# A change to a kernel

A Trainium2 kernel in raw Bass. Each change is traced through the code before it is run; then its result is given, and at the end why.

## The inputs

From the reference program:

~~~python
kernel_name = 'mk_gnn_resnorm_d2_gnn_r8_ac1039'
_drawn_inputs = setup_inputs
def setup_inputs(seed: int=0):
    np.random.seed(seed)
    _w = jnp.asarray
    def _rec_inputs():
        import jax
        import jax.numpy as jnp
        _gk = jax.random.key(seed)
        x = -0.0009044 + 1 * jax.random.normal(jax.random.fold_in(_gk, 1), (12500, 32), jnp.float32)
        src = jax.random.randint(jax.random.fold_in(_gk, 2), (400000,), 0, 12500, jnp.int32)
        dst = jax.random.randint(jax.random.fold_in(_gk, 3), (400000,), 0, 12500, jnp.int32)
        _o = jnp.argsort(dst, stable=True)
        src = src[_o]
        dst = dst[_o]
        edge_attr_32 = -9.77346e-05 + 0.999888 * jax.random.normal(jax.random.fold_in(_gk, 12), (400000, 32), jnp.float32)
        return (x, src, dst, edge_attr_32)
    x, src, dst, edge_attr_32 = _rec_inputs()
    def _L0_gnn_setup():
        import jax, jax.numpy as jnp
        import numpy as np
        N_NODES = 6250
        N_EDGES = 200000
        D_FEAT = 32
        key = jax.random.key(seed)
        k1, k2, k3, k4 = jax.random.split(key, 4)
        node_feat = jax.random.normal(k1, (N_NODES, D_FEAT), dtype=jnp.float32)
        edge_feat = jax.random.normal(k2, (N_EDGES, D_FEAT), dtype=jnp.float32)
        eps = jnp.zeros((1,), dtype=jnp.float32)
        src = jax.random.randint(k3, (N_EDGES,), 0, N_NODES, dtype=jnp.int64)
        dst = jax.random.randint(k4, (N_EDGES,), 0, N_NODES, dtype=jnp.int64)
        return {'node_feat': node_feat, 'edge_feat': edge_feat, 'eps': eps, 'src': src, 'dst': dst}
    _L0_gnn_all = _L0_gnn_setup()
    _L0_gnn_in = {k: v for k, v in _L0_gnn_all.items() if k in ('eps',)}
    del _L0_gnn_all
    def _L1_gnn_setup():
        import jax, jax.numpy as jnp
        import numpy as np
        N_NODES = 12500
        key = jax.random.key(seed)
        k1, k2, k3 = jax.random.split(key, 3)
        node_f = jax.random.normal(k1, (N_NODES, 32), dtype=jnp.float32)
        src = jax.random.randint(k2, (200000,), 0, N_NODES, dtype=jnp.int64)
        dst = jax.random.randint(k3, (200000,), 0, N_NODES, dtype=jnp.int64)
        return {'node_f': node_f, 'src': src, 'dst': dst}
    _L1_gnn_all = _L1_gnn_setup()
    _L1_gnn_in = {k: v for k, v in _L1_gnn_all.items() if k in ()}
    del _L1_gnn_all
    return {'x': x, 'src': src, 'dst': dst, 'edge_attr_32': edge_attr_32, 'L0_gnn_eps': _L0_gnn_in['eps']}
def setup_inputs(seed=0):
    import zlib
    import numpy as np
    out = dict(_drawn_inputs(seed))
    spreads = {}
    factors = {}
    for name, (base, spread) in spreads.items():
        noise = np.random.default_rng([zlib.crc32(name.encode()), seed]).standard_normal(out[name].shape)
        drawn = base * np.exp(spread * noise) if base else spread * noise
        out[name] = jnp.asarray(drawn.astype(out[name].dtype))
    for name, factor in factors.items():
        out[name] = (out[name] * factor).astype(out[name].dtype)
    return out
~~~

## The kernel

This version passes the check below. Parts that the changes do not touch are left out, as marked.

~~~python
import concourse.bass as bass
from concourse import mybir
from contextlib import ExitStack
F32, BF16, F16, I32, U32 = mybir.dt.float32, mybir.dt.bfloat16, mybir.dt.float16, mybir.dt.int32, mybir.dt.uint32
ALU = mybir.AluOpType
ACT = mybir.ActivationFunctionType
AX = mybir.AxisListType
P = 128
PARTS = 3
SPAN = 7
LN_EPS = 1e-5
ROUND = 12582912.0
def build(nc, x, src, dst, edge, eps, out, table, x1):
    N, D = x.shape
    E = src.shape[0]
    J = 25
    GE = P * J
    G = E // GE
    W = P
    C = -(-N // P)
    DE = D + 1
    D3 = PARTS * D
    TAIL = N - (P - 1) * C
    JG = 8
    JA = 16
    BANDS = [(0, P - 16), (P - 16, P - 1)]
    NC = 93
    CE0 = E - NC * GE
    NG = CE0 // (JG * P)
    KEYS = C * SPAN
    HK = KEYS // 2
    CH = 5
    CC, CS = C // 2, CH * SPAN
    HB = J // CH - 1
    BT, LT = HB * CH, CH
    HT = [13, J - 13]
    HS = [n * SPAN for n in HT]
# ... lines 38 to 41 left out
    with ExitStack() as ctx:
        def allocators(stack):
            return (lambda name, shape, dt=F32: stack.enter_context(nc.sbuf_tensor(name, shape, dt)),
                    lambda name: stack.enter_context(nc.psum_tensor(name, [P, 512], F32)))
        sb, pb = allocators(ctx)
        def sem(name):
            return ctx.enter_context(nc.semaphore(name))
# ... lines 49 to 54 left out
        ident = sb("ident", [P, P])
        fold = sb("fold", [D3, D])
# ... lines 57 to 64 left out
        eps_t = sb("eps_t", [P, 1])
        ln_eps = sb("ln_eps", [P, 1])
        acc = sb("acc", [D3, P * C + W])
        r_out = sb("r_out", [P, C])
        r_in = sb("r_in", [P, C])
        x_parts = sb("x_parts", [P, C, D3], BF16)
# ... lines 71 to 80 left out
        s_x = sem("s_x")
        s_prep = sem("s_prep")
        s_in = [sem(f"s_in{k}") for k in range(2)]
        s_mark = sem("s_mark")
# ... lines 85 to 91 stand in the diff
                self.s, self.n = s, 0
            def __call__(self, ins):
# ... lines 94 to 100 stand in the diff
            return ap.unsqueeze(1).to_broadcast([P, n, P])
        def load_indices(sp, g, n, src_d, dst_d, base_d, s):
            e0, ne = g * (n * P), n * P
            sp.dma_start(src_d, src[bass.ds(e0, ne)].rearrange("(p j) -> p j", p=P)).then_inc(s, 16)
# ... lines 105 to 107 left out
        def load_edges(sp, g, edge_d, s):
            e0 = g * GE
            sp.dma_start(edge_d.rearrange("p j d -> p (j d)"),
                         edge[bass.ds(e0, GE), :].rearrange("(p j) d -> p (j d)", p=P)).then_inc(s, 16)
        def gathers(gp, j0, j1, nodes, rows_d, src_d, s):
            for j in range(j0, j1):
                gp.indirect_dma_start(
# ... lines 115 to 122 stand in the diff
            def _(gp):
                gp.iota(iota_i[:, :], [[1, P]], base=0, channel_multiplier=0).then_inc(s_const, 1)
                gp.iota(col_i[:, :], [[0, 1]], base=0, channel_multiplier=1).then_inc(s_const, 1)
                gp.iota(keys_i, [[1, KEYS]], base=0, channel_multiplier=0).then_inc(s_const, 1)
            @block.vector
# ... lines 128 to 133 stand in the diff
                V(ve.tensor_copy(key_iota, keys_i))
                V(ve.tensor_copy(iota[:, :], iota_i[:, :]))
                V(ve.tensor_copy(iota_ps, iota_i[:, :]))
                V(ve.tensor_copy(col[:, :], col_i[:, :]))
# ... lines 138 to 173 left out
                src_t = sb("src_t", [P, 2, J], I32)
                dst_t = sb("dst_t", [P, 2, J], I32)
                base_t = sb("base_t", [P, 2, 1], I32)
                edge_t = sb("edge_t", [P, 2, J, D])
                rows = sb("rows", [P, 2, J, D])
                msg = sb("msg", [P, J, DE])
                rel = sb("rel", [P, J])
# ... lines 181 to 183 left out
                dst_hot = sb("dst_hot", [P, J, W])
# ... lines 185 to 198 left out
                first = sb("first", [J, NC])
# ... lines 200 to 212 left out
                z_rows = [[sem(f"z_rows{k}{piece}") for piece in "ab"] for k in range(2)]
# ... lines 214 to 389 left out
                    def _(gp):
                        for h in range(2):
                            gp.iota(pick_i[:, h, :], [[1, max(HT)], [0, SPAN]], base=h * HT[0], channel_multiplier=0).then_inc(s_const, 1)
                        def step(g, slot, use, building):
                            if starts(g):
                                gp.wait_ge(s_in[slot], (use + 1) * 64)
                                gp.sem_inc(s_mark, 1)
                                for piece, (j0, j1) in enumerate(HALVES):
                                    gathers(gp, j0, j1, x[:, :], rows[:, slot, :, :], src_t[:, slot, :], z_rows[slot][piece])
                        turns(gp, step)
# ... lines 400 to 434 left out
                            def sums(j0, j1):
                                for j in range(j0, j1):
                                    last = te.matmul(agg[:, :], msg[:, j, :], dst_hot[:, j, :], start=(j == 0), stop=(j == J - 1))
                                return last
# ... lines 439 to 484 left out
        def layer_1():
# ... lines 486 to 495 left out
            def within(k, lo, hi):
                return not isinstance(k, int) or lo <= k <= hi
            def up_to(k, most):
                return min(k, most) if isinstance(k, int) else k
            with ExitStack() as own:
                sb, pb = allocators(own)
                src_t = sb("src_1", [P, 2, JG], I32)
                dst_t = sb("dst_1", [P, 2, JG], I32)
                rows = sb("rows_1", [P, 2, JG, D3], BF16)
                rel = sb("rel_1", [P, JG])
                dst_hot = sb("dst_hot_1", [P, JG, W], BF16)
                hi_g = sb("hi_g1", [P, 2, LT])
                key_g = sb("key_g1", [P, 2, LT])
                hi_hot = sb("hi_hot_1", [P, 2, LT, P], BF16)
                key_hot = sb("key_hot_1", [P, 2, LT, KEYS], BF16)
# ... lines 511 to 521 stand in the diff
                l_rows = [sem(f"l_rows{k}") for k in range(2)]
                l_load = [[sem(f"l_load{k}{h}") for h in range(2)] for k in range(2)]
# ... lines 524 to 526 left out
                l_chunk = sem("l_chunk")
                l_place = sem("l_place")
# ... lines 529 to 534 stand in the diff
                l_put = sem("l_put")
                l_counts = sem("l_counts")
                l_prod = sem("l_prod")
                with nc.Block() as block:
                    @block.sync
                    def _(sp):
                        def step(k, slot, use):
                            for h in range(2):
                                if within(k, 2, NC - 1):
                                    sp.wait_ge(l_half, k * 2 + (h - 3))
                                sp.dma_start(counts[:, slot, h, 0:HB, :, :].rearrange("p q c d -> p (q c d)"),
                                             stash[h][bass.ds(k, 1), :, :].squeeze(0)).then_inc(l_load[slot][h], 16)
                        each(sp, step, NC - 1)
                    @block.gpsimd
                    def _(gp):
                        def step(k, slot, use):
                            gp.wait_ge(l_src, k + 1)
                            gp.sem_inc(s_mark, 1)
                            if within(k, 2, NG):
                                gp.wait_ge(l_sum, k - 1)
                                gp.sem_inc(s_mark, 1)
                            gathers(gp, 0, JG, table[:, :], rows[:, slot, :, :], src_t[:, slot, :], l_rows[slot])
                        each(gp, step, NG - 1)
                    @block.vector
                    def _(ve):
                        ve.sem_inc(l_moved, 1)
                        def step(k, slot, use):
# ... lines 562 to 571 left out
                            if building:
# ... lines 573 to 575 left out
                                if within(k, 2, NC - 1):
                                    ve.wait_ge(l_built, k * LT - LT)
                                ve.tensor_tensor(hi_hot[:, slot, :, :], tiles_of(iota_ps, LT), last_dim(hi_g[:, slot, :], P), ALU.is_equal)
                                for t in range(LT):
                                    last = ve.tensor_scalar(key_hot[:, slot, t, :], key_iota, key_g[:, slot, t:t + 1], None, ALU.is_equal)
# ... lines 581 to 591 stand in the diff
                                ve.tensor_tensor(dst_hot[:, :, :], tiles_of(iota_ps, JG), last_dim(rel_all[:, bass.ds(k, 1), :].squeeze(1), W),
                                                 ALU.is_equal).then_inc(l_hot, 1)
                            if placing:
# ... lines 595 to 597 left out
                                for h in range(2):
                                    last = ve.tensor_copy(slots[0:HS[h], h, :], slot_ps[0:HS[h], h * D:(h + 1) * D])
                                last.then_inc(l_place, 1)
                                first = ve.value_load(first_i[0:1, bass.ds(k - 2, 1)], min_val=0, max_val=N - 1)
                                ve.wait_ge(l_put, k - 1)
# ... lines 603 to 612 stand in the diff
                                    sc.wait_ge(l_slot, k - 1)
                                sc.activation(prod[:, :], applied[:, :], ACT.Copy).then_inc(l_prod, 1)
                            if within(k + 1, 0, NC - 1):
                                built_counts(sc, k + 1, 1 - slot)
                        def built_counts(sc, k, slot):
                            for t in range(LT):
                                sc.wait_ge(l_built, k * LT + (t + 1))
                                sc.activation(counts[:, slot, :, HB, :, t * SPAN:(t + 1) * SPAN],
                                              built[(slot * LT + t) % 2][:, :, 0:HK].rearrange("p h (c d) -> p h c d", d=SPAN), ACT.Copy).then_inc(l_counts, 1)
                        built_counts(sc, 0, 0)
                        each(sc, step, LAST)
                    @block.tensor
                    def _(te):
                        def step(k, slot, use):
                            other = 1 - slot
                            gathered = within(k, 1, NG)
                            building = within(k, 0, NC - 1)
                            applying = within(k, 1, NC)
                            placing = within(k, 2, NC + 1)
                            def build(t):
# ... lines 633 to 642 left out
                            def sum_rows():
# ... lines 644 to 647 left out
                                if within(k, 2, NG):
                                    te.wait_ge(l_added, k - 1)
# ... lines 650 to 655 stand in the diff
                                if c0 == 0:
                                    te.wait_ge(l_counts, up_to(k, NC) * LT)
                                    if within(k, 2, NC):
# ... lines 659 to 675 left out
                            def put_slots():
# ... lines 677 to 679 left out
                                for h in range(2):
                                    last = te.matmul(put, slots[0:HS[h], h, :], place_hot[0:HS[h], h, :], start=(h == 0), stop=(h == 1))
# ... lines 682 to 687 stand in the diff
                            apply(CC // 2, CC)
                            build(2)
                            apply(CC, CC + CC // 2)
                            build(3)
                            put_slots()
# ... lines 693 to 699 stand in the diff
            src_t, dst_t, rows, rel, dst_hot, agg = buffers
            v0 = V.n
            g_in, g_rows, g_v, g_a, g_pe = (sem(f"g_{what}{layer}") for what in ("in", "rows", "v", "a", "pe"))
# ... lines 703 to 705 left out
            with nc.Block() as block:
# ... lines 707 to 713 left out
                def _(sp):
                    with when_lost(sp):
                        with sp.Fori(0, groups) as g:
                            sp.wait_ge(g_v, g * VT + 1)
                            load_indices(sp, g, n, src_t[:, 0, 0:n], dst_t[:, 0, 0:n], None, g_in)
                            if layer == 0:
                                load_edges(sp, g, edge_t[:, 0, :, :], g_in)
                @block.gpsimd
                def _(gp):
                    with when_lost(gp):
                        with gp.Fori(0, groups) as g:
                            gp.wait_ge(g_in, (g + 1) * IN)
                            gp.sem_inc(s_mark, 1)
                            gathers(gp, 0, n, nodes, rows[:, 0, :, :], src_t[:, 0, :], g_rows)
# ... lines 728 to 734 stand in the diff
                            ve.tensor_copy(rel[:, 0:n], dst_t[:, 0, 0:n]).then_inc(g_v, 1)
                            if layer == 0:
                                ve.wait_ge(g_rows, (g + 1) * (16 * n))
                                ve.tensor_tensor(edge_t[:, 0, :, :], edge_t[:, 0, :, :], rows[:, 0, :, :], ALU.add).then_inc(g_v, 1)
# ... lines 739 to 749 left out
                    def _(sc):
                        with when_lost(sc):
                            with sc.Fori(0, groups) as g:
                                sc.wait_ge(g_v, g * VT + 3)
                                sc.activation(msg[:, :, 0:D], edge_t[:, 0, :, :], ACT.Relu).then_inc(g_a, 1)
                @block.tensor
                def _(te):
                    with when_lost(te):
                        with te.Fori(0, groups) as g:
                            if layer == 0:
                                te.wait_ge(g_a, g + 1)
                            else:
                                te.wait_ge(g_rows, (g + 1) * (16 * n))
                            te.sem_inc(s_mark, 1)
# ... lines 764 to 918 stand in the diff
    import concourse.bacc as _bacc
# ... lines 920 to 923 left out
    for name in _INS:
        a = _np.ascontiguousarray(inputs[name])
        arrays[f"in_{name}"] = a
        args.append(nc.dram_tensor(f"in_{name}", a.shape, _mybir.dt.from_np(a.dtype), kind="ExternalInput").ap())
# ... lines 928 to 930 left out
    table = nc.dram_tensor("table", (padded, PARTS * d), _mybir.dt.bfloat16, kind="Internal").ap()
    x1 = nc.dram_tensor("x1", (padded, d), _mybir.dt.float32, kind="Internal").ap()
# ... lines 933 to 935 left out
~~~

## The check

Each version is built for the chip and then run in the instruction-level simulator with its race detector on. The run must end, and the outputs must be finite and agree with the reference within bounds. A version can fail by a data race, a semaphore race, a deadlock, NaN or inf, wrong values, a read of memory that it has not written, or a refusal by the build. The simulator fills memory that was never written with NaN and refuses most reads of bytes that still belong to an earlier tile.

## Change 1, to the kernel above

~~~diff
--- before.py
+++ after.py
@@ -85,7 +85,6 @@
         s_v = sem("s_v")
         s_a = sem("s_a")
         s_pe = sem("s_pe")
-        s_gp = sem("s_gp")
         s_out = sem("s_out")
         class Tally:
             def __init__(self, s):
@@ -94,7 +93,7 @@
                 ins.then_inc(self.s, 1)
                 self.n += 1
                 return self.n
-        V, A, PE, GP = Tally(s_v), Tally(s_a), Tally(s_pe), Tally(s_gp)
+        V, A, PE = Tally(s_v), Tally(s_a), Tally(s_pe)
         def last_dim(ap, n):
             return ap.unsqueeze(2).to_broadcast([ap.shape[0], ap.shape[1], n])
         def tiles_of(ap, n):
@@ -115,8 +114,9 @@
                     rows_d[:, j, :], None, nodes,
                     bass.IndirectOffsetOnAxis(ap=src_d[:, j:j + 1].bitcast(U32), axis=0),
                 ).then_inc(s, 16)
-        first_layer = ctx.enter_context(ExitStack())
-        x_0 = first_layer.enter_context(nc.sbuf_tensor("x_0", [P, C, D], F32))
+        x_0 = sb("x_0", [P, C, D])
+        rstd = sb("rstd", [P, C])
+        zeros = sb("zeros", [P, 1])
         keys_i = hi_all[:, :, :].rearrange("p j g -> p (j g)")[:, 0:KEYS].bitcast(I32)
         with nc.Block() as block:
             @block.gpsimd
@@ -128,6 +128,7 @@
             def _(ve):
                 V(ve.memset(zero_bf[:, :], 0.0))
                 V(ve.memset(ones[:, :], 1.0))
+                V(ve.memset(zeros[:, :], 0.0))
                 V(ve.memset(ones_row[:, :], 1.0))
                 V(ve.memset(ln_eps[:, :], LN_EPS))
                 ve.wait_ge(s_const, 3)
@@ -511,11 +512,13 @@
                 half = CC * J * SPAN
                 counts = sb("counts", [P, 2, 2, half + 1], BF16)[:, :, :, 0:half].rearrange("p s h (q c d) -> p s h q c d", c=CC, d=CS)
                 prod = sb("prod", [D3, J * SPAN])
+                agg_sb = sb("agg_sb", [D3, W])
                 slots = sb("slots", [max(HS), 2, D])
                 place_hot = sb("place_hot", [max(HS), 2, W])
                 built = [own.enter_context(nc.psum_tensor(f"built_1{k}", [P, 2, 512], F32)) for k in range(2)]
                 applied = pb("applied")[0:D3, 0:J * SPAN]
-                agg = pb("agg_1")[0:D3, 0:W]
+                agg_bank = pb("agg_1")
+                agg, folded = agg_bank[0:D3, 0:W], agg_bank[0:D, W:2 * W]
                 small = pb("small")
                 slot_ps = small[0:max(HS), 0:2 * D]
                 put = small[0:D, 2 * D:2 * D + W]
@@ -529,6 +532,11 @@
                 l_added = sem("l_added")
                 l_moved = sem("l_moved")
                 l_sum = sem("l_sum")
+                l_copied = sem("l_copied")
+                l_folded = sem("l_folded")
+                l_clear = sem("l_clear")
+                l_root = sem("l_root")
+                l_rin = sem("l_rin")
                 l_built = sem("l_built")
                 l_half = sem("l_half")
                 l_slot = sem("l_slot")
@@ -581,11 +589,13 @@
                                 last.then_inc(l_chunk, 1)
                             if adding:
                                 base = ve.value_load(first_g[0:1, bass.ds(k - 1, 1)], min_val=0, max_val=N - 1)
-                                ve.wait_ge(l_sum, k)
+                                ve.wait_ge(l_folded, k)
+                                if isinstance(k, int) and k == 1:
+                                    ve.wait_ge(l_clear, 1)
                                 if within(k, 2, NG):
                                     ve.wait_ge(l_moved, up_to(k - 1, NC + 1))
-                                window = acc[:, bass.ds(base, W)]
-                                ve.tensor_tensor(window, window, agg[:, :], ALU.add).then_inc(l_added, 1)
+                                window = acc[0:D, bass.ds(base, W)]
+                                ve.tensor_tensor(window, window, folded, ALU.add).then_inc(l_added, 1)
                                 if within(k, 1, NG - 2):
                                     next_sources(k + 1, other)
                             if hot:
@@ -603,10 +613,23 @@
                                 ve.wait_ge(l_added, up_to(k, NG))
                                 window = acc[0:D, bass.ds(first, W)]
                                 ve.tensor_tensor(window, window, put, ALU.add).then_inc(l_moved, 1)
+                            if isinstance(k, int) and k == NC:
+                                ve.tensor_tensor(x_0[:, :, :], x_0[:, :, :], wide(rstd, 0, C), ALU.mult).then_inc(l_rin, 1)
+                                ve.wait_ge(l_root, 1)
+                                ve.reciprocal(r_in[:, :], r_in[:, :]).then_inc(l_rin, 1)
                         each(ve, step, LAST)
                     @block.scalar
                     def _(sc):
                         def step(k, slot, use):
+                            if isinstance(k, int) and k == 0:
+                                sc.activation(acc[0:D, :], zeros[0:D, 0:1].to_broadcast([D, P * C + W]), ACT.Copy).then_inc(l_clear, 1)
+                            if isinstance(k, int) and k == NC:
+                                sc.activation(r_in[:, :], r_in[:, :], ACT.Sqrt).then_inc(l_root, 1)
+                            if within(k, 1, NG):
+                                sc.wait_ge(l_sum, k)
+                                if within(k, 2, NG):
+                                    sc.wait_ge(l_folded, k - 1)
+                                sc.activation(agg_sb[:, :], agg, ACT.Copy).then_inc(l_copied, 1)
                             if within(k, 1, NC):
                                 sc.wait_ge(l_half, k * 2)
                                 if within(k, 2, NC):
@@ -650,6 +673,11 @@
                                 for j in range(JG):
                                     last = te.matmul(agg[:, :], rows[:, other, j, :], dst_hot[:, j, :], start=(j == 0), stop=(j == JG - 1))
                                 last.then_inc(l_sum, 1)
+                            def fold_rows():
+                                if not gathered:
+                                    return
+                                te.wait_ge(l_copied, k)
+                                te.matmul(folded, fold[:, :], agg_sb[:, :], start=True, stop=True).then_inc(l_folded, 1)
                             def apply(c0, c1):
                                 if not applying:
                                     return
@@ -682,6 +710,7 @@
                                 last.then_inc(l_put, 1)
                             sum_rows()
                             apply(0, CC // 2)
+                            fold_rows()
                             fold_slots()
                             build(0)
                             build(1)
@@ -693,7 +722,7 @@
                             apply(CC + CC // 2, C)
                             build(4)
                         each(te, step, LAST)
-                general_sums(1, table[:, :], CH, D3, (src_t, dst_t, rows, rel, dst_hot, agg), None, None)
+                general_sums(1, table[:, :], CH, D, (src_t, dst_t, rows, rel, dst_hot, agg), None, None)
         def general_sums(layer, nodes, n, M, buffers, edge_t, msg):
             groups = E // (n * P)
             assert groups * n * P == E
@@ -728,7 +757,7 @@
                 @block.vector
                 def _(ve):
                     with when_lost(ve):
-                        ve.memset(acc[:, :], 0.0).then_inc(g_v, 1)
+                        ve.memset(acc[0:M, :], 0.0).then_inc(g_v, 1)
                         with ve.Fori(0, groups) as g:
                             v = g * VT + 1
                             ve.wait_ge(g_in, (g + 1) * IN)
@@ -764,155 +793,243 @@
                             with te.Fori(0, C) as w:
                                 te.wait_ge(g_v, g * VT + w * 3 + (B + 2))
                                 for j in range(n):
-                                    lhs = msg[:, j, :] if layer == 0 else rows[:, 0, j, :]
-                                    last = te.matmul(agg[0:M, :], lhs, dst_hot[:, j, :], start=(j == 0), stop=(j == n - 1))
+                                    parts = [msg[:, j, :]] if layer == 0 else [rows[:, 0, j, m * D:(m + 1) * D] for m in range(PARTS)]
+                                    for m, part in enumerate(parts):
+                                        last = te.matmul(agg[0:M, :], part, dst_hot[:, j, :], start=(j + m == 0), stop=(j == n - 1 and m == len(parts) - 1))
                                 last.then_inc(g_pe, 1)
-        def in_steps(steps, loaded):
-            tallies = {"vector": V, "scalar": A, "tensor": PE, "gpsimd": GP}
-            done, ahead = dict(loaded), {engine: t.n for engine, t in tallies.items()}
-            for engine, name, _, _ in steps:
-                if engine in tallies:
-                    ahead[engine] += 1
-                    done[name] = (tallies[engine].s, ahead[engine])
-            with nc.Block() as block:
-                for engine, register in (("vector", block.vector), ("scalar", block.scalar),
-                                         ("tensor", block.tensor), ("gpsimd", block.gpsimd), ("sync", block.sync)):
-                    mine = [step for step in steps if step[0] == engine]
-                    if not mine:
-                        continue
-                    @register
-                    def _(eng, mine=mine, engine=engine):
-                        for _, name, after, issue in mine:
-                            for a in after:
-                                eng.wait_ge(*done[a])
-                            if engine in tallies:
-                                tallies[engine](issue(eng))
-                            else:
-                                issue(eng)
-        def finish(layer, x_n):
-            K, TC = (DE, 14) if layer == 0 else (D3, 5)
-            rounds = [(c, min(TC, C - c)) for c in range(0, C, TC)]
-            CUT = -(-len(rounds) // 2)
+        TC = 14
+        FR = [(c, min(TC, C - c)) for c in range(0, C, TC)]
+        CUT = 4
+        PART = [(0, CUT * TC), (CUT * TC, C)]
+        def wide(ap, c0, c1):
+            return ap[:, c0:c1].unsqueeze(2).to_broadcast([P, c1 - c0, D])
+        def finish_0():
             with ExitStack() as own:
                 sb, pb = allocators(own)
-                y = sb(f"y{layer}", [P, C, D])
-                sq = sb(f"sq{layer}", [P, C, D])
-                stat = sb(f"stat{layer}", [P, C])
-                var = sb(f"var{layer}", [P, C])
-                rstd = sb(f"rstd{layer}", [P, C])
-                scale = sb(f"scale{layer}", [P, C])
-                turn = [pb(f"turn{layer}{k}") for k in range(4)]
-                steps, loaded = [], {}
-                def add(engine, name, after, issue):
-                    steps.append((engine, name, after, issue))
-                def turned(te, k):
-                    c0, n = rounds[k]
-                    for t in range(n):
-                        c = c0 + t
-                        last = te.transpose(turn[k % 4][:, t * K:(t + 1) * K], acc[0:K, c:c + (P - 1) * C + 1:C], ident[0:K, 0:K])
-                    return last
-                def round_steps(k):
-                    c0, n = rounds[k]
-                    bank = turn[k % 4][:, 0:n * K]
-                    y_k, x_k, r_k = y[:, c0:c0 + n, :], x_n[:, c0:c0 + n, :], r_in[:, c0:c0 + n]
-                    if layer == 0:
-                        bank = bank.rearrange("p (t m) -> p t m", m=K)
-                        return [("vector", f"y {k}", [f"turned {k}", "eps"], lambda ve: ve.scalar_tensor_tensor(
-                                    y_k, x_k, eps_t[:, 0:1], bank[:, :, 0:D], ALU.mult, ALU.add)),
-                                ("vector", f"used {k}", [], lambda ve: ve.tensor_scalar(r_k, bank[:, :, D], 1.0, None, ALU.max))]
-                    return [("vector", f"used {k}", [f"turned {k}"], lambda ve: ve.tensor_reduce(
-                                y_k, bank.rearrange("p (t a f) -> p t f a", a=PARTS, f=D), AX.X, ALU.add))]
-                for k in range(len(rounds)):
-                    add("tensor", f"turned {k}", [f"used {k - 4}"] if k >= 4 else [], lambda te, k=k: turned(te, k))
-                cut = rounds[CUT][0]
-                parts = [(0, cut, CUT - 1), (cut, C, len(rounds) - 1)]
-                queues = []
-                for h, (c0, c1, last_round) in enumerate(parts):
-                    def wide(ap, c0=c0, c1=c1):
-                        return ap[:, c0:c1].unsqueeze(2).to_broadcast([P, c1 - c0, D])
-                    def of(t, c0=c0, c1=c1):
-                        return t[:, c0:c1, 0:D]
-                    def cols(t, c0=c0, c1=c1):
-                        return t[:, c0:c1]
-                    q = []
-                    def step(engine, name, after, issue, h=h, q=q):
-                        q.append((engine, f"{name} {'ab'[h]}", [f"{a} {'ab'[h]}" if isinstance(a, str) else f"{a[0]}" for a in after], issue))
-                    for k in range(h * CUT, last_round + 1):
-                        q.extend(round_steps(k))
-                    last_sums = (f"used {last_round}",)
-                    if layer == 0:
-                        step("vector", "out", [], lambda ve, cols=cols: ve.tensor_scalar(cols(r_out), cols(hist), 1.0, None, ALU.max))
-                        step("scalar", "root out", ["out"], lambda sc, cols=cols: sc.activation(cols(r_out), cols(r_out), ACT.Sqrt))
-                        step("scalar", "root in", [last_sums], lambda sc, cols=cols: sc.activation(cols(r_in), cols(r_in), ACT.Sqrt))
-                    else:
-                        step("vector", "normed", [last_sums], lambda ve, of=of, wide=wide: ve.tensor_tensor(of(y), of(y), wide(r_in), ALU.mult))
-                        step("vector", "y", ["normed", ("x_n",)], lambda ve, of=of: ve.tensor_tensor(of(y), of(y), of(x_n), ALU.add))
-                    step("vector", "total", [last_sums] if layer == 0 else ["y"], lambda ve, of=of, cols=cols: ve.tensor_reduce(cols(stat), of(y), AX.X, ALU.add))
-                    step("vector", "mean", ["total"], lambda ve, cols=cols: ve.tensor_scalar(cols(stat), cols(stat), 1.0 / D, None, ALU.mult))
-                    step("vector", "centred", ["mean"], lambda ve, of=of, wide=wide: ve.tensor_tensor(of(y), of(y), wide(stat), ALU.subtract))
-                    step("scalar", "squares", ["centred"], lambda sc, of=of: sc.activation(of(sq), of(y), ACT.Square))
-                    step("vector", "var", ["squares"], lambda ve, of=of, cols=cols: ve.tensor_reduce(cols(var), of(sq), AX.X, ALU.add))
-                    step("scalar", "deviation", ["var"], lambda sc, cols=cols: sc.activation(
-                        cols(rstd), cols(var), ACT.Sqrt, bias=ln_eps[:, 0:1], scale=1.0 / D))
-                    step("vector", "rstd", ["deviation"], lambda ve, cols=cols: ve.reciprocal(cols(rstd), cols(rstd)))
-                    if layer == 0:
-                        step("vector", "r_out", ["root out"], lambda ve, cols=cols: ve.reciprocal(cols(r_out), cols(r_out)))
-                        step("vector", "r_in", ["root in"], lambda ve, cols=cols: ve.reciprocal(cols(r_in), cols(r_in)))
-                        step("vector", "scale", ["rstd", "r_out"], lambda ve, cols=cols: ve.tensor_tensor(cols(scale), cols(rstd), cols(r_out), ALU.mult))
-                        step("vector", "left 0", ["scale"], lambda ve, of=of, wide=wide: ve.tensor_tensor(of(sq), of(y), wide(scale), ALU.mult))
-                        for n in range(PARTS):
-                            def cut(c0=c0, c1=c1, n=n):
-                                return x_parts[:, c0:c1, n * D:(n + 1) * D]
-                            step("scalar", f"part {n}", [f"left {n}"], lambda sc, of=of, cut=cut: sc.activation(cut(), of(sq), ACT.Copy))
-                            if n < PARTS - 1:
-                                step("vector", f"left {n + 1}", [f"part {n}"], lambda ve, of=of, cut=cut: ve.tensor_tensor(of(sq), of(sq), cut(), ALU.subtract))
-                        step("sync", "table", [f"part {PARTS - 1}"], lambda sp, c0=c0, c1=c1: sp.dma_start(
-                            table.rearrange("(p c) d -> p (c d)", c=C)[:, c0 * D3:c1 * D3], x_parts[:, c0:c1, :].rearrange("p c d -> p (c d)")).then_inc(s_out, 16))
-                    step("vector", "output", ["rstd"], lambda ve, of=of, wide=wide: ve.tensor_tensor(of(x_n), of(y), wide(rstd), ALU.mult))
-                    if layer == 0:
-                        step("sync", "kept", ["output"], lambda sp, c0=c0, c1=c1: sp.dma_start(
-                            x1.rearrange("(p c) d -> p (c d)", c=C)[:, c0 * D:c1 * D], x_n[:, c0:c1, :].rearrange("p c d -> p (c d)")).then_inc(s_out, 16))
-                    else:
-                        for n, (p0, p1) in enumerate(BANDS):
-                            step("sync", f"stored {n}", ["output"] if n == 0 else [], lambda sp, c0=c0, c1=c1, p0=p0, p1=p1: sp.dma_start(
-                                out[p0 * C:p1 * C, :].rearrange("(p c) d -> p (c d)", c=C)[:, c0 * D:c1 * D],
-                                x_n[p0:p1, c0:c1, :].rearrange("p c d -> p (c d)")).then_inc(s_out, 16))
-                        if c0 < TAIL:
-                            step("sync", "last stored", [], lambda sp, c0=c0, c1=min(c1, TAIL): sp.dma_start(
-                                out[(P - 1) * C + c0:(P - 1) * C + c1, :].rearrange("(p c) d -> p (c d)", p=1),
-                                x_n[P - 1:P, c0:c1, :].rearrange("p c d -> p (c d)")).then_inc(s_out, 16))
-                    queues.append(q)
-                if layer == 0:
-                    def ready(ve):
+                y = x_0
+                sq = sb("sq0", [P, C, D])
+                stat = sb("stat0", [P, C])
+                var = sb("var0", [P, C])
+                scale = sb("scale0", [P, C])
+                turn = [pb(f"turn0{k}") for k in range(4)]
+                f_turn = sem("f_turn")
+                f_used = sem("f_used")
+                f_eps = sem("f_eps")
+                f_degree = sem("f_degree")
+                f_root = sem("f_root")
+                f_stat = sem("f_stat")
+                f_centred = sem("f_centred")
+                f_squares = sem("f_squares")
+                f_var = sem("f_var")
+                f_dev = sem("f_dev")
+                f_scale = sem("f_scale")
+                f_left = sem("f_left")
+                f_part = sem("f_part")
+                f_table = sem("f_table")
+                def part_of(h, n):
+                    c0, c1 = PART[h]
+                    return x_parts[:, c0:c1, n * D:(n + 1) * D]
+                with nc.Block() as block:
+                    @block.tensor
+                    def _(te):
+                        for k, (c0, n) in enumerate(FR):
+                            if k >= 4:
+                                te.wait_ge(f_used, k - 3)
+                            for t in range(n):
+                                last = te.transpose(turn[k % 4][:, t * DE:(t + 1) * DE], acc[0:DE, c0 + t:c0 + t + (P - 1) * C + 1:C], ident[0:DE, 0:DE])
+                            last.then_inc(f_turn, 1)
+                    @block.vector
+                    def _(ve):
+                        def sums(k):
+                            c0, n = FR[k]
+                            bank = turn[k % 4][:, 0:n * DE].rearrange("p (t m) -> p t m", m=DE)
+                            ve.wait_ge(f_turn, k + 1)
+                            ve.scalar_tensor_tensor(y[:, c0:c0 + n, :], x_0[:, c0:c0 + n, :], eps_t[:, 0:1], bank[:, :, 0:D], ALU.mult, ALU.add)
+                            ve.tensor_scalar(r_in[:, c0:c0 + n], bank[:, :, D], 1.0, None, ALU.max).then_inc(f_used, 1)
+                        def mean(h):
+                            c0, c1 = PART[h]
+                            ve.wait_ge(f_used, (CUT, len(FR))[h])
+                            ve.tensor_reduce(stat[:, c0:c1], y[:, c0:c1, :], AX.X, ALU.add).then_inc(f_stat, 1)
+                            ve.wait_ge(f_stat, 2 * h + 1)
+                            ve.tensor_scalar(stat[:, c0:c1], stat[:, c0:c1], 1.0 / D, None, ALU.mult).then_inc(f_stat, 1)
+                        def centred(h):
+                            c0, c1 = PART[h]
+                            ve.wait_ge(f_stat, 2 * h + 2)
+                            ve.tensor_tensor(y[:, c0:c1, :], y[:, c0:c1, :], wide(stat, c0, c1), ALU.subtract).then_inc(f_centred, 1)
+                        def variance(h):
+                            c0, c1 = PART[h]
+                            ve.wait_ge(f_squares, h + 1)
+                            ve.tensor_reduce(var[:, c0:c1], sq[:, c0:c1, :], AX.X, ALU.add).then_inc(f_var, 1)
+                        def scaled(h):
+                            c0, c1 = PART[h]
+                            ve.wait_ge(f_dev, h + 1)
+                            ve.reciprocal(rstd[:, c0:c1], rstd[:, c0:c1]).then_inc(f_scale, 1)
+                            ve.wait_ge(f_scale, 2 * h + 2)
+                            ve.tensor_tensor(scale[:, c0:c1], rstd[:, c0:c1], r_out[:, c0:c1], ALU.mult).then_inc(f_scale, 1)
+                            ve.wait_ge(f_scale, 2 * h + 3)
+                            ve.tensor_tensor(sq[:, c0:c1, :], y[:, c0:c1, :], wide(scale, c0, c1), ALU.mult).then_inc(f_left, 1)
+                        def left(h, after_left, after_part):
+                            c0, c1 = PART[h]
+                            ve.wait_ge(f_left, after_left)
+                            ve.wait_ge(f_part, after_part)
+                            ve.tensor_tensor(sq[:, c0:c1, :], sq[:, c0:c1, :], part_of(h, 0), ALU.subtract).then_inc(f_left, 1)
+                        def last_part(h, after_left, after_part):
+                            c0, c1 = PART[h]
+                            ve.wait_ge(f_left, after_left)
+                            ve.wait_ge(f_part, after_part)
+                            ve.tensor_tensor(part_of(h, 2), sq[:, c0:c1, :], part_of(h, 1), ALU.subtract).then_inc(f_table, 1)
                         ve.wait_ge(s_x, 64)
-                        return ve.tensor_scalar(eps_t[:, :], eps_t[:, :], 2.0, None, ALU.add)
-                    add("vector", "eps", [], ready)
-                else:
-                    add("sync", "x_n", [], lambda sp: sp.dma_start(x_n[:, :, :].rearrange("p c d -> p (c d)"), x1.rearrange("(p c) d -> p (c d)", c=C)).then_inc(s_x, 16))
-                    loaded["x_n"] = (s_x, 80)
-                first, second = queues
-                ahead = sum(len(round_steps(k)) for k in range(CUT))
-                steps += first[:ahead]
-                del first[:ahead]
-                while first or second:
-                    steps += first[:1] + second[:1]
-                    del first[:1], second[:1]
-                if layer == 0:
-                    add("gpsimd", "cleared", ["output b"], lambda gp: gp.memset(acc[:, :], 0.0))
-                stores = sum(engine == "sync" and name != "x_n" for engine, name, _, _ in steps)
-                stored[0] += 16 * stores
-                def all_stored(sp, n=stored[0]):
-                    sp.wait_ge(s_out, n)
-                add("sync", "all stored", [], all_stored)
-                in_steps(steps, loaded)
-        stored = [0]
-        hist = first_layer.enter_context(nc.psum_tensor("hist", [P, 512], F32))[:, 0:C]
-        layer_0()
-        finish(0, x_0)
-        first_layer.close()
+                        ve.tensor_scalar(eps_t[:, :], eps_t[:, :], 2.0, None, ALU.add).then_inc(f_eps, 1)
+                        ve.tensor_scalar(r_out[:, :], hist[:, :], 1.0, None, ALU.max).then_inc(f_degree, 1)
+                        ve.wait_ge(f_eps, 1)
+                        for k in range(CUT - 1):
+                            sums(k)
+                        ve.wait_ge(f_root, 1)
+                        ve.reciprocal(r_out[:, :], r_out[:, :]).then_inc(f_scale, 1)
+                        sums(CUT - 1)
+                        mean(0)
+                        sums(CUT)
+                        centred(0)
+                        for k in range(CUT + 1, len(FR)):
+                            sums(k)
+                        mean(1)
+                        variance(0)
+                        centred(1)
+                        scaled(0)
+                        variance(1)
+                        left(0, 1, 1)
+                        scaled(1)
+                        last_part(0, 2, 2)
+                        left(1, 3, 3)
+                        last_part(1, 4, 4)
+                    @block.scalar
+                    def _(sc):
+                        def squares(h):
+                            c0, c1 = PART[h]
+                            sc.wait_ge(f_centred, h + 1)
+                            sc.activation(sq[:, c0:c1, :], y[:, c0:c1, :], ACT.Square).then_inc(f_squares, 1)
+                        def deviation(h):
+                            c0, c1 = PART[h]
+                            sc.wait_ge(f_var, h + 1)
+                            sc.activation(rstd[:, c0:c1], var[:, c0:c1], ACT.Sqrt, bias=ln_eps[:, 0:1], scale=1.0 / D).then_inc(f_dev, 1)
+                        def part(h, n, after_left):
+                            c0, c1 = PART[h]
+                            sc.wait_ge(f_left, after_left)
+                            sc.activation(part_of(h, n), sq[:, c0:c1, :], ACT.Copy).then_inc(f_part, 1)
+                        sc.wait_ge(f_degree, 1)
+                        sc.activation(r_out[:, :], r_out[:, :], ACT.Sqrt).then_inc(f_root, 1)
+                        squares(0)
+                        deviation(0)
+                        squares(1)
+                        part(0, 0, 1)
+                        deviation(1)
+                        part(0, 1, 2)
+                        part(1, 0, 3)
+                        part(1, 1, 4)
+                    @block.sync
+                    def _(sp):
+                        for h, (c0, c1) in enumerate(PART):
+                            sp.wait_ge(f_table, h + 1)
+                            sp.dma_start(table.rearrange("(p c) d -> p (c d)", c=C)[:, c0 * D3:c1 * D3],
+                                         x_parts[:, c0:c1, :].rearrange("p c d -> p (c d)")).then_inc(s_out, 16)
+                        sp.wait_ge(s_out, 32)
+        def finish_1():
+            with ExitStack() as own:
+                sb, pb = allocators(own)
+                x_n = x_0
+                y = sb("y1", [P, C, D])
+                sq = sb("sq1", [P, C, D])
+                stat = sb("stat1", [P, C])
+                var = sb("var1", [P, C])
+                turn = [pb(f"turn1{k}") for k in range(4)]
+                h_turn = sem("h_turn")
+                h_used = sem("h_used")
+                h_stat = sem("h_stat")
+                h_centred = sem("h_centred")
+                h_squares = sem("h_squares")
+                h_var = sem("h_var")
+                h_dev = sem("h_dev")
+                h_rstd = sem("h_rstd")
+                h_done = sem("h_done")
+                with nc.Block() as block:
+                    @block.tensor
+                    def _(te):
+                        for k, (c0, n) in enumerate(FR):
+                            if k >= 4:
+                                te.wait_ge(h_used, k - 3)
+                            for t in range(n):
+                                last = te.transpose(turn[k % 4][:, t * D:(t + 1) * D], acc[0:D, c0 + t:c0 + t + (P - 1) * C + 1:C], ident[0:D, 0:D])
+                            last.then_inc(h_turn, 1)
+                    @block.vector
+                    def _(ve):
+                        def normed(k):
+                            c0, n = FR[k]
+                            ve.wait_ge(h_turn, k + 1)
+                            ve.tensor_tensor(y[:, c0:c0 + n, :], turn[k % 4][:, 0:n * D].rearrange("p (t m) -> p t m", m=D),
+                                             wide(r_in, c0, c0 + n), ALU.mult).then_inc(h_used, 1)
+                        def mean(h):
+                            c0, c1 = PART[h]
+                            ve.wait_ge(h_used, (CUT, len(FR))[h])
+                            ve.tensor_tensor(y[:, c0:c1, :], y[:, c0:c1, :], x_n[:, c0:c1, :], ALU.add).then_inc(h_stat, 1)
+                            ve.wait_ge(h_stat, 3 * h + 1)
+                            ve.tensor_reduce(stat[:, c0:c1], y[:, c0:c1, :], AX.X, ALU.add).then_inc(h_stat, 1)
+                            ve.wait_ge(h_stat, 3 * h + 2)
+                            ve.tensor_scalar(stat[:, c0:c1], stat[:, c0:c1], 1.0 / D, None, ALU.mult).then_inc(h_stat, 1)
+                        def centred(h):
+                            c0, c1 = PART[h]
+                            ve.wait_ge(h_stat, 3 * h + 3)
+                            ve.tensor_tensor(y[:, c0:c1, :], y[:, c0:c1, :], wide(stat, c0, c1), ALU.subtract).then_inc(h_centred, 1)
+                        def variance(h):
+                            c0, c1 = PART[h]
+                            ve.wait_ge(h_squares, h + 1)
+                            ve.tensor_reduce(var[:, c0:c1], sq[:, c0:c1, :], AX.X, ALU.add).then_inc(h_var, 1)
+                        def result(h):
+                            c0, c1 = PART[h]
+                            ve.wait_ge(h_dev, h + 1)
+                            ve.reciprocal(rstd[:, c0:c1], rstd[:, c0:c1]).then_inc(h_rstd, 1)
+                            ve.wait_ge(h_rstd, h + 1)
+                            ve.tensor_tensor(x_n[:, c0:c1, :], y[:, c0:c1, :], wide(rstd, c0, c1), ALU.mult).then_inc(h_done, 1)
+                        for k in range(CUT):
+                            normed(k)
+                        mean(0)
+                        normed(CUT)
+                        centred(0)
+                        for k in range(CUT + 1, len(FR)):
+                            normed(k)
+                        variance(0)
+                        mean(1)
+                        result(0)
+                        centred(1)
+                        variance(1)
+                        result(1)
+                    @block.scalar
+                    def _(sc):
+                        for h, (c0, c1) in enumerate(PART):
+                            sc.wait_ge(h_centred, h + 1)
+                            sc.activation(sq[:, c0:c1, :], y[:, c0:c1, :], ACT.Square).then_inc(h_squares, 1)
+                            sc.wait_ge(h_var, h + 1)
+                            sc.activation(rstd[:, c0:c1], var[:, c0:c1], ACT.Sqrt, bias=ln_eps[:, 0:1], scale=1.0 / D).then_inc(h_dev, 1)
+                    @block.sync
+                    def _(sp):
+                        stores = 0
+                        for h, (c0, c1) in enumerate(PART):
+                            sp.wait_ge(h_done, h + 1)
+                            for p0, p1 in BANDS:
+                                sp.dma_start(out[p0 * C:p1 * C, :].rearrange("(p c) d -> p (c d)", c=C)[:, c0 * D:c1 * D],
+                                             x_n[p0:p1, c0:c1, :].rearrange("p c d -> p (c d)")).then_inc(s_out, 16)
+                                stores += 1
+                            if c0 < TAIL:
+                                t1 = min(c1, TAIL)
+                                sp.dma_start(out[(P - 1) * C + c0:(P - 1) * C + t1, :].rearrange("(p c) d -> p (c d)", p=1),
+                                             x_n[P - 1:P, c0:t1, :].rearrange("p c d -> p (c d)")).then_inc(s_out, 16)
+                                stores += 1
+                        sp.wait_ge(s_out, 32 + 16 * stores)
+        with nc.psum_tensor("hist", [P, 512], F32) as hist_bank:
+            hist = hist_bank[:, 0:C]
+            layer_0()
+            finish_0()
         layer_1()
-        with nc.sbuf_tensor("x_1", [P, C, D], F32) as x_1:
-            finish(1, x_1)
+        finish_1()
 _INS = ['x', 'src', 'dst', 'edge_attr_32', 'L0_gnn_eps']
 def kernel(**inputs):
     import numpy as _np
~~~

### Trace

1. Hunks in order.
 - `s_gp` and tally `GP` go.
 - `x_0`, `rstd` and `zeros` become kernel-long SBUF; `zeros` gets a memset.
 - Layer 1 gains `agg_sb` [96,128] and `folded`, which is `agg_bank[0:D, W:2*W]` in the bank of `agg`. New semaphores: `l_copied`, `l_folded`, `l_clear`, `l_root`, `l_rin`.
 - Vector's add waits on `l_folded` and reads `folded`. At k == NC it scales `x_0` and inverts `r_in`.
 - Scalar clears `acc[0:D]` at k == 0, takes the root of `r_in` at k == NC, and copies `agg` to `agg_sb` at the head of each step 1..NG.
 - Tensor gains `fold_rows()` between `apply(0, CC // 2)` and `fold_slots()`.
 - `general_sums` takes M = D with three part matmuls; its memset is cut to `acc[0:M]`.
 - `finish` and `in_steps` become `finish_0` and `finish_1`; `x1` is no longer used.

2. Constants: C = 98, LT = CH = 5, NC = 93, CE0 = 400000 - 297600 = 102400, NG = 100, TAIL = 12500 - 127*98 = 54. `within` returns True for a symbolic k, so the ends, where a condition is False, must be Python ints. Thus k = 0, 1 and 93 are ints, and the `isinstance` branches are reached.

3. `zeros`: vector writes it in the preparation block, and scalar reads it in a later block. Does the acc clear meet the first add? Vector at k == 1 has `ve.wait_ge(l_clear, 1)`, and later adds follow in vector order. Closed by that wait.

4. Bank `agg_1`: can `folded` with start=True harm `agg`? The Trainium skill's PSUM page says first_mm clears bits over bank and quadrants, not data. The group of `sum_rows` has stopped before the fold, so its values stay. The next `sum_rows` waits `l_added >= k-1`, so vector has finished reading `folded`. Scalar's read of `agg` ends before the fold through `te.wait_ge(l_copied, k)`. No collision arises from these pairs. `dst_hot` reuse was guarded by `l_sum`; `l_folded` k implies it.

5. Where does scalar stand when tensor asks for `l_copied`? Scalar's program order from the printed lines:
 - `built_counts(sc, 0, 0)`: waits `l_built` >= 1..5.
 - step 0: clear; no copy, because `within(0, 1, NG)` is False; no prod; then `within(1, 0, NC - 1)` holds, so `built_counts(sc, 1, 1)` waits `l_built` >= 6, 7, 8, 9, 10.
 - step 1: `sc.wait_ge(l_sum, 1)`, the copy, `l_copied` = 1, then `sc.wait_ge(l_half, 2)`, prod, `built_counts(sc, 2, 0)`.
 The copy for k = 1 therefore stands behind a wait for `l_built` >= 10.

6. Which tensor step raises `l_built` to 6? The body of `build(t)` is left out, so its group must come from its users.
 - `building = within(k, 0, NC - 1)` covers steps 0..92, exactly the 93 groups, with nothing printed as a pre-build before `each(te, step, LAST)`.
 - `applying = within(k, 1, NC)` waits `l_counts >= k*LT`, groups 0..k-1, so step k applies group k-1.
 - Vector reuses its hot slot at k after `l_built >= k*LT - LT`, the builds of groups 0..k-2.
 - Scalar waits `k*LT + (t + 1)` for build t of group k.
 All agree that step k makes five builds of group k, one count each. Tensor step 0 ends with `l_built` = 5.

7. Tensor step 1 by hand:
 - `sum_rows()`: rows of group 0, `l_sum` = 1.
 - `apply(0, 24)`: needs `l_counts` >= 5, which `built_counts(sc, 0, 0)` supplies.
 - `fold_rows()`: `gathered = within(1, 1, NG)` is True, so `te.wait_ge(l_copied, 1)`.
 - only then `fold_slots()`, `build(0)`, `build(1)`, and so on, the first of which would make `l_built` 6.
 Scalar waits for `l_built` >= 6 inside step 0 and has not reached its step 1 copy. Tensor waits for `l_copied` >= 1 before its first build of step 1. `l_copied` is raised only by that one activation.

8. Does anything let either side pass? Could scalar overtake its wait? Both are instructions of one engine stream, and the skill calls ScalarE's queue strict FIFO. Could tensor's builds overtake the wait? MATMULs start and complete in program order. Could five builds of step 0 give more than 5 counts? Two counts per build would satisfy scalar's exact wait for a later t before its tile exists, which contradicts the passing code. The cycle stands for every schedule.

9. Did the old code have the same cross? There scalar's step 1 began with `l_half >= 2`, and no tensor wait before the builds of step 1 needed scalar's step 1. Prod of step k came behind `built_counts(k)`, and tensor's builds of step k did not depend on it. The new wait is what closes the ring.

10. Remaining places, briefly. `finish_0`: FR is seven rounds of 14, 14*33 = 462 columns, and bank reuse waits `f_used >= k-3`. `f_scale` runs 1, 2, 3, 4, 5 against waits 2, 3, 4, 5. `f_left` and `f_part` waits 1,1 / 2,2 / 3,3 / 4,4 match scalar's order part(0,0), part(0,1), part(1,0), part(1,1). No cycle there.
 `finish_1`: `h_stat` 1..6 matches. Stores are 3 for the first half (0 < 54) and 2 for the second, so the wait is 32 + 80 = 112. The x_0 in-place use is ordered by vector. The layer 1 space total cannot be formed, since several persistent tensors are left out.

11. Forecast: the numerics of the fold and both finishing blocks look sound. The ring of step 7 is met in layer 1 at its second tensor step, on every schedule, before any output is stored. Tensor should hang at `l_copied >= 1`, scalar at `l_built >= 6`, and vector at `l_folded >= 1`.

Verdict before the run: it deadlocks (chance of passing: 4 in 100).

### Result

The version deadlocked.

~~~text
DeadlockException: Deadlock detected!
simulate(): machine quiescent with 21 timeline(s) still parked — deadlock:
  core 0 I-3823: parked on SemWait { wait: SyncWait { sync_type: semaphore, id: 154, ant_name: Some("l_src"), wait_mode: sem_ge_reg, wait_value: None, wait_reg: Some("Pool_tmp_3820") }, receive_overhead_ns: 8 }
  core 0 I-4144: parked on SemWait { wait: SyncWait { sync_type: semaphore, id: 163, ant_name: Some("l_folded"), wait_mode: sem_ge_imm, wait_value: Some(1), wait_reg: None }, receive_overhead_ns: 11 }
  core 0 I-4598: parked on SemWait { wait: SyncWait { sync_type: semaphore, id: 167, ant_name: Some("l_built"), wait_mode: sem_ge_imm, wait_value: Some(6), wait_reg: None }, receive_overhead_ns: 8 }
[cut]
~~~

## Trying a fix

Step 7 found it. I-4144 is vector's `l_folded` wait for 1; I-4598 is scalar's `l_built` wait for 6. Tensor's `l_copied` line is cut. The repair must put copy k after prod k-1 but before `built_counts` k, so it moves into the preceding step's tail.

~~~diff
--- before.py
+++ after.py
@@ -626,9 +626,4 @@
                             if isinstance(k, int) and k == NC:
                                 sc.activation(r_in[:, :], r_in[:, :], ACT.Sqrt).then_inc(l_root, 1)
-                            if within(k, 1, NG):
-                                sc.wait_ge(l_sum, k)
-                                if within(k, 2, NG):
-                                    sc.wait_ge(l_folded, k - 1)
-                                sc.activation(agg_sb[:, :], agg, ACT.Copy).then_inc(l_copied, 1)
                             if within(k, 1, NC):
                                 sc.wait_ge(l_half, k * 2)
@@ -636,4 +631,9 @@
                                     sc.wait_ge(l_slot, k - 1)
                                 sc.activation(prod[:, :], applied[:, :], ACT.Copy).then_inc(l_prod, 1)
+                            if within(k + 1, 1, NG):
+                                sc.wait_ge(l_sum, k + 1)
+                                if within(k + 1, 2, NG):
+                                    sc.wait_ge(l_folded, k)
+                                sc.activation(agg_sb[:, :], agg, ACT.Copy).then_inc(l_copied, 1)
                             if within(k + 1, 0, NC - 1):
                                 built_counts(sc, k + 1, 1 - slot)
~~~

Copy k now needs only the sums of tensor step k and fold k-1, both ahead of fold k, so builds can follow. Prod k-1 still precedes the copy. The count stays 100: scalar steps 0 to 99 copy groups 1 to 100. No space is added. The remaining risk is in left-out waits and in `finish_1`, which the first fault kept from running; its printed counts agree. Chance of passing: 85 in 100.

The patched version passed the check.

The run confirms that the moved copy ends the hang and that `finish_1` passes; the patched version was not run on a chip. It cures the fault, and all 100 copies and the count lookahead stay. "must put" is too strong: with the copy left in its place, moving the fold behind the builds, and `put_slots()` behind the fold, could also break the ring. Nor does the order force a move into the preceding step's tail: moving the counts of group k behind copy k would give the same order of the two. "needs only" is false too: copy k also stands behind prod k-1's waits on `l_half` and `l_slot`.

## Why change 1 failed

The rule is the code's: two in-order streams may not each wait for an increment that stands behind the other's wait. Before the change scalar had the same lookahead, but tensor had no `l_copied` wait before its builds. A chip would hang too: the PSUM page of the Trainium skill gives ScalarE a strict FIFO and keeps MATMULs in program order.

The trace in hindsight. Step 7 decided it, resting on scalar's order from step 5 and the count from step 6. Recounted: the turn banks of `finish_0` take 14*33 = 462 columns, and the final store wait is 32 + 16*5 = 112. Step 6 inferred the left-out `build(t)` from its users, and the parked wait, `k * LT + (t + 1)` = 1*5 + 1 = 6 for k = 1 and t = 0, agrees with it. Step 9's claim that tensor's builds did not depend on prod also rests on left-out lines; the patched version still has scalar wait for all five builds of group k in `built_counts` before prod k, and it passes, so the claim holds. The failing run never reached `finish_1`; the patched version keeps both finishing blocks unchanged, which settles in the simulator step 10's view of them. Step 10 left the layer 1 space open, and the build went through.

To carry over. When a new handoff between two engines is put into a software-pipelined loop, list each engine's waits in program order for the first two steps, and check whether the producer already runs a group ahead on something the consumer issues only after the new wait.
